# A change to a kernel

A Trainium2 kernel in Tile. Each change is traced through the code before it is run; then its result is given, and at the end why.

## The inputs

The reference program's inputs, by name, type and shape:

~~~text
x: float32 [4, 512, 256]
ctx_768: float32 [4, 512, 192]
L0_attn_conv_w: float32 [256, 1, 4]
L0_attn_conv_b: float32 [256]
L0_attn_qk_w: float32 [512, 256]
L0_attn_v_w: float32 [512, 256]
L0_attn_g_w: float32 [512, 256]
L0_attn_g_b: float32 [512]
L0_attn_o_w: float32 [256, 512]
L0_attn_ln_g: float32 [256]
L0_attn_ln_b: float32 [256]
L0_attn_freqs: float32 [16, 32]
L0_attn_gamma: float32 [16, 1, 1]
L0_xattn_Wq: float32 [256, 256]
L0_xattn_bq: float32 [256]
L0_xattn_Wk: float32 [192, 256]
L0_xattn_bk: float32 [256]
L0_xattn_Wv: float32 [192, 256]
L0_xattn_bv: float32 [256]
L0_xattn_Wo: float32 [256, 256]
L0_xattn_bo: float32 [256]
L0_ffn_gate_w: float32 [12, 256]
L0_ffn_expert_bias: float32 [12]
L0_ffn_w1: float32 [8, 512, 256]
L0_ffn_w2: float32 [8, 256, 512]
L1_attn_W_f: float32 [768, 256]
L1_attn_b_f: float32 [768]
L1_attn_W_down: float32 [256, 384]
L1_xattn_W_d2v: float32 [256, 192]
L1_xattn_b_d2v: float32 [256]
L1_xattn_W_img: float32 [256, 256]
L1_xattn_b_img: float32 [256]
L1_xattn_W_txt: float32 [256, 256]
L1_xattn_b_txt: float32 [256]
L1_xattn_W_att0: float32 [128, 256]
L1_xattn_b_att0: float32 [128]
L1_xattn_W_att1: float32 [128, 256]
L1_xattn_b_att1: float32 [128]
L1_xattn_W_f1: float32 [1024, 512]
L1_xattn_b_f1: float32 [1024]
L1_xattn_W_f2: float32 [256, 1024]
L1_xattn_b_f2: float32 [256]
L1_ffn_w_gate: float32 [8, 256]
L1_ffn_w_in: float32 [8, 1024, 256]
L1_ffn_w_out: float32 [8, 256, 1024]
~~~

## The kernel

This version passes the check below. Parts that the changes do not touch are left out, as marked.

~~~python
import math
from contextlib import ExitStack
import concourse.bass as bass
import concourse.tile as tile
from concourse import bass_isa, mybir
from concourse._compat import with_exitstack
from concourse.masks import make_identity
F32 = mybir.dt.float32
F32R = mybir.dt.float32r
BF16 = mybir.dt.bfloat16
I32 = mybir.dt.int32
AF = mybir.ActivationFunctionType
ALU = mybir.AluOpType
AX = mybir.AxisListType
PSUM = bass.MemoryType.PSUM
P = 128
NB = 4
T = 512
D = 256
N = NB * T
QT = T // P
NT = N // P
DC = D // P
EPS = 1e-5
PI_A = 6.28125
PI_B = 0.0019340515136718750
PI_C = 1.25566566566703841e-06
TWO_PI_INV = 0.15915494309189535
MAGIC = 12582912.0
FLT_MAX = 3.4028234663852886e38
CLAMP = 10000.0
class Kernel:
    def __init__(self, ctx, tc, a, out):
        self.ctx, self.tc, self.nc, self.a, self.out = ctx, tc, tc.nc, a, out
        nc = self.nc
        self.const = ctx.enter_context(tc.tile_pool(name="const", bufs=1))
        self.keep = ctx.enter_context(tc.tile_pool(name="keep", bufs=1))
        self.h_pool = ctx.enter_context(tc.tile_pool(name="h", bufs=2))
        self.small = ctx.enter_context(tc.tile_pool(name="small", bufs=4))
        self.open_psum()
        ctx.callback(self.close_psum)
        self.risks = self.keep.tile([P, 4 * NB], F32, name="risks")
        self.fine = self.keep.tile([P, NB], F32, name="fine")
        self.x = self.keep.tile([P, NT, D], F32, name="x_sb")
        for b in range(NB):
            nc.sync.dma_start(
                self.x[:, self.tiles(b), :],
                a["x"][b * T : (b + 1) * T, :].rearrange("(i p) d -> p i d", p=P),
            )
        self.ht = self.keep.tile([P, DC, N], F32, name="ht")
        self.ident = self.const.tile([P, P], F32, name="ident")
        make_identity(nc, self.ident)
        self.ones = self.const.tile([P, P], F32, name="ones_pp")
        nc.gpsimd.memset(self.ones, 1.0)
        self.magic = self.const.tile([P, 1], F32, name="magic")
        nc.gpsimd.memset(self.magic, MAGIC)
        self.by_head = self.const.tile([P, 4, 16], F32, name="by_head")
        self.spread = self.const.tile([16, 4, P], F32, name="spread")
        for t, pattern, cm in (
            (self.by_head, [[P, 4], [-32, 16]], 1),
            (self.spread, [[P, 4], [1, P]], -32),
        ):
            nc.gpsimd.memset(t, 1.0)
            nc.gpsimd.affine_select(
                out=t, in_=t, pattern=pattern, compare_op=ALU.is_ge, fill=0.0, base=0, channel_multiplier=cm
            )
            nc.gpsimd.affine_select(
                out=t,
                in_=t,
                pattern=[[-s, n] for s, n in pattern],
                compare_op=ALU.is_ge,
                fill=0.0,
                base=31,
                channel_multiplier=-cm,
            )
        self.sum_row = self.const.tile([P, 4, 16], F32, name="sum_row")
        nc.gpsimd.memset(self.sum_row, 0.0)
        nc.gpsimd.affine_select(
            out=self.sum_row,
            in_=self.sum_row,
            pattern=[[P, 4], [-32, 16]],
            compare_op=ALU.not_equal,
            fill=1.0,
            base=-16,
            channel_multiplier=1,
        )
        self.iota12 = self.const.tile([P, 12], F32, name="iota12")
        nc.gpsimd.iota(
            self.iota12, pattern=[[1, 12]], base=0, channel_multiplier=0, allow_small_or_imprecise_dtypes=True
        )
        self.iota12_up = self.const.tile([P, 12], F32, name="iota12_up")
        nc.vector.tensor_scalar_add(self.iota12_up, self.iota12, 64.0)
    def open_psum(self):
        self.psum = ExitStack()
        self.ps1 = self.psum.enter_context(self.tc.tile_pool(name="ps1", bufs=4, space=PSUM))
        self.ps2 = self.psum.enter_context(self.tc.tile_pool(name="ps2", bufs=2, space=PSUM))
    def close_psum(self):
        self.psum.close()
    @staticmethod
    def tiles(b):
        return slice(b * QT, (b + 1) * QT)
    @staticmethod
    def cols(b):
        return slice(b * T, (b + 1) * T)
    def load(self, pool, name, shape=None, src=None, eng=None):
        src = self.a[name] if src is None else src
        t = pool.tile(list(shape or src.shape), F32, name=f"{name}_sb")
        (eng or self.nc.sync).dma_start(t, src)
        return t
    def load_rows(self, pool, name, p=P):
        src = self.a[name]
        n, f = src.shape
        t = pool.tile([p, n // p, f], F32, name=f"{name}_sb")
        self.nc.sync.dma_start(t, src.rearrange("(c p) f -> p c f", p=p))
        return t
    def load_all(self, pool, name):
        src = self.a[name]
        t = pool.tile([P, src.shape[1]], F32, name=f"{name}_sb")
        self.nc.sync.dma_start(t, src.to_broadcast([P, src.shape[1]]))
        return t
    def bank(self, name):
        return self.ps1.tile([P, 512], F32, tag="bank", name=name)
    def pair(self, name):
        return self.ps2.tile([P, 2, 512], F32, tag="pair", name=name)
    def rstd(self, var, n):
        nc = self.nc
        v = self.small.tile([P, n], F32, tag="ln_v", name="ln_v")
        nc.vector.tensor_scalar_add(v, var, EPS)
        s = self.small.tile([P, n], F32, tag="ln_s", name="ln_s")
        nc.scalar.activation(s, v, AF.Sqrt)
        y = self.small.tile([P, n], F32, tag="ln_y", name="ln_y")
        nc.vector.reciprocal(y, s)
        u = self.small.tile([P, n], F32, tag="ln_u", name="ln_u")
# ... lines 134 to 136 left out
        r = self.small.tile([P, n], F32, tag="ln_r", name="ln_r")
        nc.vector.tensor_mul(r, y, u)
        return r
    def normed(self, dst, srcs):
        nc, n = self.nc, len(srcs)
        st = self.small.tile([P, n, nc.vector.BN_STATS_DIM], F32, tag="ln_st", name="ln_st")
        mv = self.small.tile([P, n, nc.vector.BN_AGGR_DIM], F32, tag="ln_mv", name="ln_mv")
        for i, s in enumerate(srcs):
            nc.vector.bn_stats(st[:, i, :], s)
            nc.vector.bn_aggr(mv[:, i, :], st[:, i, :])
        r = self.rstd(mv[:, :, 1], n)
        for i, s in enumerate(srcs):
            nc.vector.tensor_scalar(dst[:, i, :], s, mv[:, i, 0:1], r[:, i : i + 1], ALU.subtract, ALU.mult)
    def layer_norm(self, b):
        h = self.h_pool.tile([P, QT, D], F32, tag="h", name=f"h_{b}")
        self.normed(h, [self.x[:, t, :] for t in range(NT)[self.tiles(b)]])
        return h
    def turned(self, h, dst):
        nc = self.nc
        for c in range(DC):
            ps = self.bank("turn")
            for i in range(QT):
                nc.tensor.transpose(ps[:, i * P : (i + 1) * P], h[:, i, c * P : (c + 1) * P], self.ident)
            if c % 2:
                nc.scalar.copy(dst(c), ps)
            else:
                nc.vector.tensor_copy(dst(c), ps)
    def product(self, out, pairs):
        for i, (lhs_t, rhs) in enumerate(pairs):
            self.nc.tensor.matmul(out, lhs_t, rhs, start=(i == 0), stop=(i == len(pairs) - 1))
def l0_attn(k):
    nc, tc, a = k.nc, k.tc, k.a
    with tc.tile_pool(name="l0a_w", bufs=1) as wp, tc.tile_pool(name="l0a", bufs=2) as wk:
# ... lines 170 to 175 left out
        one_row = wp.tile([P, T], F32, name="one_row")
        nc.gpsimd.memset(one_row, 1.0)
        time = wp.tile([P, T], F32, name="time")
        nc.gpsimd.iota(time, pattern=[[1, T]], base=0, channel_multiplier=0, allow_small_or_imprecise_dtypes=True)
        cos = wp.tile([P, 4, T], F32, name="cos")
        for m in range(4):
            ang = wk.tile([P, T], F32, tag="t0", name=f"ang_{m}")
            nc.vector.tensor_scalar_mul(ang, time, freqs[:, m : m + 1])
            turns = wk.tile([P, T], F32, tag="t1", name=f"turns_{m}")
# ... lines 185 to 191 left out
        dec = wp.tile([16, 2, T], F32, name="dec")
        power = wp.tile([16, 10], F32, name="power")
# ... lines 194 to 201 left out
        decay = wp.tile([P, 4, 2, T], F32, name="decay")
# ... lines 203 to 207 left out
        for b in range(NB):
            h = k.layer_norm(b)
            hp = wk.tile([P, DC, T + 3], F32, tag="hp", name=f"hp_{b}")
            nc.gpsimd.memset(hp[:, :, 0:3], 0.0)
            k.turned(h, lambda c: hp[:, c, 3:])
            xc = wk.tile([P, DC, T], F32, tag="xc", name=f"xc_{b}")
# ... lines 214 to 221 left out
            q = wk.tile([P, 4, T + 1], F32, tag="q", name=f"q_{b}")
            nc.gpsimd.memset(q[:, :, 0:1], 0.0)
            vgd = wk.tile([P, 4, T], F32, tag="vgd", name=f"vgd_{b}")
            sq = wk.tile([P, 4, T], F32, tag="sq", name=f"sq_{b}", bufs=1)
            for m in range(4):
# ... lines 227 to 234 left out
                g = wk.tile([P, T], F32, tag="t0", name=f"g_{b}_{m}")
# ... lines 236 to 240 left out
            rn = wk.tile([16, T], F32, tag="rn", name=f"rn_{b}")
# ... lines 242 to 244 left out
            o = wk.tile([P, 4, T], F32, tag="o", name=f"o_{b}")
            for m in range(4):
# ... lines 247 to 249 left out
                term = wk.tile([P, T], F32, tag="t1", name=f"term_{b}_{m}")
                nc.gpsimd.tensor_add(term, q[:, m, 0:T], cos[:, m, :])
                nc.vector.tensor_mul(term, term, vgd[:, m, :])
                mem = wk.tile([P, T], F32, tag="t2", name=f"mem_{b}_{m}")
                nc.vector.tensor_tensor_scan(mem, one_row, term, 0.0, ALU.mult, ALU.add)
                qr = wk.tile([P, T], F32, tag="t3", name=f"qr_{b}_{m}")
# ... lines 256 to 261 left out
            y = wk.tile([P, QT, D], F32, tag="y", name=f"y_{b}")
# ... lines 263 to 268 left out
def l0_xattn_clamped(k):
    nc, tc = k.nc, k.tc
    with (
        tc.tile_pool(name="l0x_w", bufs=1) as wp,
        tc.tile_pool(name="l0x", bufs=2) as wk,
        tc.tile_pool(name="l0x_s", bufs=6) as sp,
    ):
# ... lines 276 to 280 left out
        mean_w = wp.tile([P, 1], F32, name="mean_w")
        nc.gpsimd.memset(mean_w, 1.0 / T)
        att = wp.tile([P, 4, N], F32, name="att")
        mean_v = wp.tile([P, NB * 4], F32, name="mean_v")
        nans = wp.tile([P, 2 * NB * 4], F32, name="nans")
        for b in range(NB):
# ... lines 287 to 291 left out
            ctx = wk.tile([96, 2, T], F32, tag="ctx", name=f"ctx_{b}")
            nc.sync.dma_start(ctx, k.a["ctxT"][:, k.cols(b)].rearrange("(c p) t -> p c t", p=96))
            qt = wk.tile([P, 4, T], F32, tag="qt", name=f"qt_{b}")
            kt = wk.tile([P, 4, T], F32, tag="kt", name=f"kt_{b}")
            for m in range(4):
# ... lines 297 to 303 left out
                for j, t in enumerate((qt, kt)):
                    is_nan = wk.tile([P, T], F32, tag="is_nan", name=f"is_nan_{b}_{m}_{j}")
# ... lines 306 to 308 left out
            v = wk.tile([P, QT, 16, 32], F32, tag="v", name=f"v_{b}")
# ... lines 310 to 326 left out
            for m in range(4):
                av = k.bank(f"av_{b}_{m}")
                for i in range(QT):
                    tag, cut = f"{b}_{m}_{i}", slice(i * P, (i + 1) * P)
                    top = sp.tile([P, 4], F32, tag="top", name=f"top_{tag}")
                    e = wk.tile([P, 4, T], F32, tag="e", name=f"e_{tag}")
# ... lines 333 to 343 left out
                    et = wk.tile([P, 4, QT, P], F32, tag="et", name=f"et_{tag}")
# ... lines 345 to 360 left out
            rs = wk.tile([16, T], F32, tag="rs", name=f"rs_{b}")
# ... lines 362 to 366 left out
        bad = k.small.tile([P, 1], F32, tag="bad", name="bad")
        nc.vector.tensor_reduce(bad, nans, AX.X, ALU.max)
        bad_all = k.small.tile([P, 1], F32, tag="bad", name="bad_all")
        nc.gpsimd.partition_all_reduce(bad_all, bad, P, bass_isa.ReduceOp.max)
        mask = k.small.tile([P, 1], I32, tag="mask", name="mask")
# ... lines 372 to 386 left out
def l0_xattn(k):
    nc, tc = k.nc, k.tc
    k.close_psum()
    with ExitStack() as es:
        pool = lambda n, bufs, **kw: es.enter_context(tc.tile_pool(name=n, bufs=bufs, **kw))
        wp, wk, sp = pool("l0x_w", 1), pool("l0x", 2), pool("l0x_s", 3)
        ps_misc, ps_s = pool("l0x_misc", 2, space=PSUM), pool("l0x_score", 3, space=PSUM)
        dram = pool("l0x_d", 3, space=bass.MemoryType.DRAM)
        def bank(name):
            return ps_misc.tile([P, 512], F32, tag="bank", name=name)
        w_o, w_v = k.load_rows(wp, "Wo"), k.load_rows(wp, "Wv", 96)
        b_o = k.load_all(wp, "bo")
        w, bias = {}, {}
        for n, p, scale in (("k", 96, 1.0), ("q", P, 0.25)):
            w[n] = wp.tile([p, 2, 256], F32, name=f"w_{n}")
            wide = wk.tile([P, 2, T], F32, tag="e", name=f"wide_{n}", bufs=12)[:p]
# ... lines 403 to 408 left out
            bias[n] = wp.tile([P, 2], F32, name=f"b_{n}")
# ... lines 410 to 414 left out
        v_bias = wp.tile([P, 4], F32, name="v_bias")
# ... lines 416 to 419 left out
        v_wide = wk.tile([P, 4, P], F32, tag="v_wide", name="v_wide", bufs=1)
        nc.vector.tensor_copy(v_wide, v_bias[:, :, None].to_broadcast([P, 4, P]))
        ps = bank("v_bias")
        k.product(ps[:, :D], [(v_wide[:, m, :], w_o[:, m, :]) for m in range(4)])
        nc.vector.tensor_add(b_o, b_o, ps[:, :D])
        weighed = [wp.tile([P, QT, 4, 32], F32, name=f"weighed_{j}") for j in range(2)]
# ... lines 426 to 428 left out
        def tokens(b):
            h = k.layer_norm(b)
            for c in range(DC):
                ps = bank("turn")
                for i in range(QT):
                    nc.tensor.transpose(ps[:, i * P : (i + 1) * P], h[:, i, c * P : (c + 1) * P], k.ident)
                nc.scalar.copy(k.ht[:, c, k.cols(b)], ps)
            xb = k.x[:, k.tiles(b), :]
            nc.gpsimd.tensor_add(xb, xb, b_o[:, None, :].to_broadcast([P, QT, D]))
        def values(b):
            ctx = ctxs[b] = wk.tile([96, 2, T], F32, tag="ctx", name=f"ctx_{b}")
            nc.sync.dma_start(ctx, k.a["ctxT"][:, k.cols(b)].rearrange("(c p) t -> p c t", p=96))
            v = vs[b] = wk.tile([P, QT, 16, 16], F32, tag="v", name=f"v_{b}")
            for j2 in range(0, QT, 2):
                ps = bank(f"v_{b}_{j2}").rearrange("p (i d) -> p i d", d=D)
                for j in range(2):
                    at = (j2 + j) * P
                    k.product(ps[:, j, :], [(ctx[:, c, at : at + P], w_v[:, c, :]) for c in range(2)])
                nc.scalar.copy(v[:, j2 : j2 + 2].rearrange("p i h d -> p i (h d)"), ps)
        def split(b, mc, n):
# ... lines 449 to 452 left out
            two = wk.tile([P, 2, T], F32R, tag=f"two_{n}", name=f"two_{n}_{b}_{mc}")
# ... lines 454 to 458 left out
            far = dram.tile([2, 16, 8, T], F32, tag=f"far_{n}", name=f"far_{n}_{b}_{mc}")
# ... lines 460 to 462 left out
        def gather(b, mc):
            far_k, far_q = fars["k", b, mc], fars["q", b, mc]
            key = wk.tile([P, 4, T], F32R, tag="key", name=f"key_{b}_{mc}")
            query = wk.tile([P, 4, T], F32R, tag="query", name=f"query_{b}_{mc}")
# ... lines 467 to 477 left out
        def exponents(u, p, j):
# ... lines 479 to 481 left out
            if (p, j) == (0, 0):
                tops_of_unit[u] = sp.tile([P, QT, 4], F32, tag="tops", name=f"tops_{u}")
            ps = ps_s.tile([P, 2, T], F32, tag="score", name=f"score_{u}_{p}_{j}")
# ... lines 485 to 491 left out
            e = es_of[u, p, j] = wk.tile([P, 2, T], F32, tag="e", name=f"e_{u}_{p}_{j}", bufs=12)
            for i in range(2):
                nc.scalar.activation(e[:, i, :], ps[:, i, :], AF.Exp, bias=top[:, i : i + 1])
        def weigh(u):
# ... lines 496 to 498 left out
            low = sp.tile([P, 4], F32, tag="low", name=f"low_{u}")
# ... lines 500 to 502 left out
            least = sp.tile([4, 1], F32, tag="least", name=f"least_{u}")
            nc.vector.tensor_reduce(least, ps[:4, :P], AX.X, ALU.min)
            diag = sp.tile([4, 4], F32, tag="diag", name=f"diag_{u}")
            nc.vector.tensor_scalar_mul(diag, k.ident[:4, :4], least)
            k.product(ps[:, P : P + 4], [(k.ones[:4, :], diag)])
            behind = sp.tile([P, QT, 4], F32, tag="behind", name=f"behind_{u}")
# ... lines 509 to 532 left out
        def share(b):
            att = atts[b]
            far = dram.tile([4, 4, T], F32, tag="far_sum", name=f"far_sum_{b}")
            nc.sync.dma_start(far, att[16:P:32])
            inverse = sp.tile([P, 64], F32, tag="inverse", name=f"inverse_{b}")
            flat = "a b (c t) -> (a b c) t"
            nc.sync.dma_start(inverse, far.rearrange(flat, t=64))
            fine = sp.tile([P, 64], F32, tag="fine", name=f"fine_{b}")
            nc.vector.tensor_scalar(fine, inverse, 1e-20, None, ALU.is_gt)
            nc.vector.tensor_reduce(k.fine[:, b : b + 1], fine, AX.X, ALU.min)
            nc.vector.tensor_scalar_max(inverse, inverse, 1e-30)
            nc.vector.reciprocal(inverse, inverse)
            back = dram.tile([4, 4, T], F32, tag="far_inverse", name=f"far_inverse_{b}")
            nc.sync.dma_start(back.rearrange(flat, t=64), inverse)
            shares = wk.tile([P, 4, T], F32, tag="shares", name=f"shares_{b}", bufs=1)
            for r in range(4):
                nc.sync.dma_start(
                    shares[32 * r : 32 * r + 32], back[r : r + 1].to_broadcast([32, 4, T])
                )
            nc.gpsimd.tensor_mul(att, att, shares)
        def project(b, i2):
            att = atts[b]
            ps = bank(f"xo_{b}_{i2}").rearrange("p (i d) -> p i d", d=D)
            for i in range(2):
                at = (i2 + i) * P
                k.product(ps[:, i, :], [(att[:, m, at : at + P], w_o[:, m, :]) for m in range(4)])
            t = b * QT + i2
            nc.vector.tensor_add(k.x[:, t : t + 2, :], k.x[:, t : t + 2, :], ps)
        values(0)
# ... lines 562 to 569 left out
        for u in range(units + 1):
            b, m = divmod(u, 4)
            if m == 0 and b < NB:
                atts[b] = wk.tile([P, 4, T], F32, tag="att", name=f"att_{b}")
            then = {n: [] for n in range(8)}
            if u:
                then[1].append(lambda: weigh(u - 1))
                then[3].append(lambda: gather_values(u - 1, (0, 1)))
                then[5].append(lambda: gather_values(u - 1, (2, 3)))
                if m == 0:
                    then[5].append(lambda: share(b - 1))
            if 1 <= b < NB and m == 2:
                then[0].append(lambda: project(b - 1, 0))
                then[2].append(lambda: project(b - 1, 2))
            if b + 1 < NB:
                if m == 0:
                    then[2].append(lambda: values(b + 1))
                    then[6].append(lambda: tokens(b + 1))
                elif m == 1:
                    then[2].append(lambda: split(b + 1, 0, "k"))
                    then[4].append(lambda: split(b + 1, 0, "q"))
                elif m == 2:
                    then[0].append(lambda: gather(b + 1, 0))
                    then[4].append(lambda: split(b + 1, 1, "k"))
                    then[6].append(lambda: split(b + 1, 1, "q"))
            if m == 0 and 1 <= b < NB:
                then[0].append(lambda: gather(b, 1))
            for n in range(8):
                if u < units:
                    exponents(u, n // 4, n % 4)
                for step in then[n]:
                    step()
        for i2 in (0, 2):
            project(NB - 1, i2)
    k.open_psum()
def top_two(k, lg, n):
    nc, small = k.nc, k.small
    wide = [P, QT, n]
    def spread(t):
        return t[:, :, None].to_broadcast(wide)
    iota = k.iota12[:, None, :n].to_broadcast(wide)
    iota_up = k.iota12_up[:, None, :n].to_broadcast(wide)
    left = lg
    tops, picks = [], []
    for which in range(2):
        top = small.tile([P, QT], F32, tag=f"top{which}", name=f"top{which}")
        nc.vector.tensor_reduce(top, left, AX.X, ALU.max)
        at = small.tile(wide, F32, tag="tt_at", name="tt_at")
        nc.vector.tensor_tensor(at, left, spread(top), ALU.is_equal)
        nc.vector.scalar_tensor_tensor(at, at, -64.0, iota_up, ALU.mult, ALU.add)
        first = small.tile([P, QT], F32, tag="tt_first", name="tt_first")
        nc.vector.tensor_reduce(first, at, AX.X, ALU.min)
        pick = small.tile(wide, F32, tag=f"pick{which}", name=f"pick{which}")
        nc.vector.tensor_tensor(pick, iota, spread(first), ALU.is_equal)
        if which == 0:
            cap = small.tile(wide, F32, tag="tt_cap", name="tt_cap")
            nc.vector.tensor_scalar(cap, pick, -2.0, 1.0, ALU.mult, ALU.add)
            left = small.tile(wide, F32, tag="tt_left", name="tt_left")
            nc.vector.scalar_tensor_tensor(left, cap, FLT_MAX, lg, ALU.mult, ALU.min)
        tops.append(top)
        picks.append(pick)
    gap = small.tile([P, QT], F32, tag="tt_gap", name="tt_gap")
    nc.vector.tensor_sub(gap, tops[0], tops[1])
    share = small.tile([P, 2, QT], F32, tag="tt_share", name="tt_share")
    for which, sign in enumerate((1.0, -1.0)):
        nc.scalar.activation(share[:, which, :], gap, AF.Sigmoid, scale=sign)
        nc.vector.tensor_mul(picks[which], picks[which], spread(share[:, which, :]))
    w = small.tile(wide, F32, tag="tt_w", name="tt_w", bufs=NB)
    nc.vector.tensor_add(w, picks[0], picks[1])
    return w
def gate(k, b, ht, w_gate, bias, n):
    nc = k.nc
    ps = k.bank(f"gate_{b}")[:, : QT * n].rearrange("p (i e) -> p i e", e=n)
    for i in range(QT):
        at = b * T + i * P
        k.product(ps[:, i, :], [(ht[:, c, at : at + P], w_gate[:, c, :]) for c in range(DC)])
    lg = k.small.tile([P, QT, n], F32, tag="lg", name=f"lg_{b}")
    if bias is None:
        nc.vector.tensor_copy(lg, ps)
    else:
        nc.vector.tensor_add(lg, ps, bias[:, None, :].to_broadcast([P, QT, n]))
    return top_two(k, lg, n)
def l0_ffn(k):
    nc, tc = k.nc, k.tc
    with tc.tile_pool(name="l0f_w", bufs=1) as wp, tc.tile_pool(name="l0f", bufs=2) as wk:
        w_gate, b_gate = k.load_rows(wp, "gate_wT"), k.load_all(wp, "gate_b")
        gates = []
        for b in range(NB):
            h = k.layer_norm(b)
            k.turned(h, lambda c: k.ht[:, c, k.cols(b)])
            w = gate(k, b, k.ht, w_gate, b_gate, 12)
            gates.append(w)
            zero = k.small.tile([P, QT], F32, tag="zero", name=f"zero_{b}")
            nc.vector.tensor_reduce(zero, w[:, :, 8:], AX.X, ALU.add)
            for i in range(QT):
                xt = k.x[:, b * QT + i, :]
                nc.vector.scalar_tensor_tensor(xt, h[:, i, :], zero[:, i : i + 1], xt, ALU.mult, ALU.add)
        for e in range(8):
            w1 = wk.tile([P, DC, 512], F32, tag="w1", name=f"w1_{e}")
            nc.sync.dma_start(w1, k.a["w1T"][e].rearrange("(c p) f -> p c f", p=P))
            w2 = wk.tile([P, 4, D], F32, tag="w2", name=f"w2_{e}")
            nc.sync.dma_start(w2, k.a["w2T"][e].rearrange("(c p) f -> p c f", p=P))
            for b in range(NB):
                act = wk.tile([P, 4, T], F32, tag="act", name=f"act_{e}_{b}")
                for f in range(4):
                    ps = k.bank(f"f1_{e}_{b}_{f}")
                    k.product(ps, [(w1[:, c, f * P : (f + 1) * P], k.ht[:, c, k.cols(b)]) for c in range(DC)])
                    nc.scalar.activation(act[:, f, :], ps, AF.Silu)
                ps = k.pair(f"f2_{e}_{b}").rearrange("p a (i d) -> p (a i) d", d=D)
                for i in range(QT):
                    k.product(ps[:, i, :], [(act[:, f, i * P : (i + 1) * P], w2[:, f, :]) for f in range(4)])
                    xt = k.x[:, b * QT + i, :]
                    nc.vector.scalar_tensor_tensor(xt, ps[:, i, :], gates[b][:, i, e : e + 1], xt, ALU.mult, ALU.add)
def l1_attn(k):
    nc, tc = k.nc, k.tc
    with tc.tile_pool(name="l1a_w", bufs=1) as wp, tc.tile_pool(name="l1a", bufs=2) as wk:
        w_f, w_down = k.load_rows(wp, "W_fT"), k.load_rows(wp, "W_downT")
        b_f = k.load(wp, "b_f")
        neg_b = wp.tile([P, 6], F32, name="neg_b")
        nc.vector.tensor_scalar_mul(neg_b, b_f, -1.0)
        for b in range(NB):
            h = k.layer_norm(b)
            k.turned(h, lambda c: k.ht[:, c, k.cols(b)])
            state = wk.tile([P, 3, T], F32, tag="state", name=f"state_{b}")
            for m in range(3):
                ps = k.pair(f"f_{b}_{m}")
                for j in range(2):
                    cut = slice((3 * j + m) * P, (3 * j + m + 1) * P)
                    k.product(ps[:, j, :], [(w_f[:, c, cut], k.ht[:, c, k.cols(b)]) for c in range(DC)])
                z = wk.tile([P, T], F32, tag="z", name=f"z_{b}_{m}")
                nc.scalar.activation(z, ps[:, 0, :], AF.Sigmoid, bias=b_f[:, m : m + 1])
                fade = wk.tile([P, T], F32, tag="fade", name=f"fade_{b}_{m}")
                nc.scalar.activation(fade, ps[:, 0, :], AF.Sigmoid, bias=neg_b[:, m : m + 1], scale=-1.0)
                g = wk.tile([P, T], F32, tag="g", name=f"g1_{b}_{m}")
                nc.scalar.activation(g, ps[:, 1, :], AF.Sigmoid, bias=b_f[:, 3 + m : 4 + m])
                up = wk.tile([P, T], F32, tag="up", name=f"up_{b}_{m}")
                nc.vector.tensor_scalar(up, ps[:, 1, :], b_f[:, 3 + m : 4 + m], 0.0, ALU.add, ALU.max)
                nc.vector.scalar_tensor_tensor(g, g, 0.5, up, ALU.min, ALU.add)
                nc.gpsimd.tensor_mul(g, g, z)
                nc.vector.tensor_tensor_scan(state[:, m, :], fade, g, 0.5, ALU.mult, ALU.add)
            ps = k.pair(f"down_{b}").rearrange("p a (i d) -> p (a i) d", d=D)
            for i in range(QT):
                k.product(ps[:, i, :], [(state[:, m, i * P : (i + 1) * P], w_down[:, m, :]) for m in range(3)])
            xb = k.x[:, k.tiles(b), :]
            nc.vector.tensor_add(xb, xb, ps)
class Ternary:
    def __init__(self, k, pool, tmp, name, p=P):
# ... lines 717 to 719 left out
        w = tmp.tile([p, c, fo], F32, tag="w", name=f"{name}_sb")
        nc.sync.dma_start(w, k.a[name].rearrange("(c p) f -> p c f", p=p))
        total = k.small.tile([p, 1], F32, tag="w_sum", name=f"{name}_sum")
        nc.vector.tensor_reduce(total, w, AX.XY, ALU.add, apply_absolute_value=True)
        ps = k.bank(f"{name}_total")
        k.product(ps[:, 0:1], [(k.ones[:p, :], total)])
        self.scale = pool.tile([P, 1], F32, name=f"{name}_scale")
        nc.vector.tensor_scalar(self.scale, ps[:, 0:1], 1.0 / (fi * fo), 1e-5, ALU.mult, ALU.max)
        half = k.small.tile([P, 2], F32, tag="w_half", name=f"{name}_half")
        nc.vector.tensor_scalar_mul(half[:, 0:1], self.scale, 0.5)
        nc.vector.tensor_scalar_mul(half[:, 1:2], self.scale, -0.5)
        low = tmp.tile([p, c, fo], BF16, tag="low", name=f"{name}_low")
        nc.vector.tensor_scalar(low, w, half[:p, 1:2], None, ALU.is_lt)
        self.q = pool.tile([p, c, fo], BF16, name=f"{name}_q")
        flat = "p c f -> p (c f)"
# ... lines 735 to 737 left out
class Steps:
    def __init__(self, k, tops, pool, name):
        nc = k.nc
        self.k = k
        one = k.small.tile([P, 1], F32, tag="st_one", name=f"{name}_one")
        nc.vector.tensor_reduce(one, tops, AX.X, ALU.max)
        top = k.small.tile([P, 1], F32, tag="st_top", name=f"{name}_top")
        nc.gpsimd.partition_all_reduce(top, one, P, bass_isa.ReduceOp.max)
        self.step = pool.tile([P, 1], F32, name=f"{name}_step")
        nc.vector.tensor_scalar(self.step, top, 1e-8, 1.0 / 127.0, ALU.max, ALU.mult)
        self.inverse = pool.tile([P, 1], F32, name=f"{name}_inverse")
        nc.vector.reciprocal(self.inverse, self.step)
    def quantize(self, dst, src, tmp, on_act=False):
        nc, p = self.k.nc, src.shape[0]
        t = tmp.tile(list(src.shape), F32, tag="q_tmp", name="q_tmp")
        if on_act:
            nc.scalar.activation(t, src, AF.Identity, scale=self.inverse[:p], bias=self.k.magic[:p])
        else:
            nc.vector.tensor_scalar(t, src, self.inverse[:p], MAGIC, ALU.mult, ALU.add)
        nc.vector.tensor_scalar_sub(dst, t, MAGIC)
    def scale_with(self, weight, pool, name):
        s = pool.tile([P, 1], F32, name=name)
        self.k.nc.vector.tensor_mul(s, weight.scale, self.step)
        return s
def greatest(k, dst, src):
    k.nc.vector.tensor_reduce(dst, src, AX.X, ALU.max, apply_absolute_value=True)
def l1_images(k):
    nc, tc = k.nc, k.tc
    late = k.late = k.ctx.enter_context(tc.tile_pool(name="late", bufs=1))
    with tc.tile_pool(name="l1i_w", bufs=2) as tw:
# ... lines 768 to 773 left out
    k.img_mean = late.tile([P, DC, NB], F32, name="img_mean")
    k.q_cat = late.tile([P, DC, N], BF16, name="q_cat")
    k.folded = late.tile([P, DC, 8, D], F32, name="folded")
    k.keys = ExitStack()
    kp = k.keys.enter_context(tc.tile_pool(name="keys", bufs=1))
    k.key_t = [kp.tile([P, N], F32, name=f"key_t{n}") for n in range(2)]
    k.key = [kp.tile([P, NT, P], F32, name=f"key{n}") for n in range(2)]
    with tc.tile_pool(name="l1i", bufs=1) as wp, tc.tile_pool(name="l1i_t", bufs=2) as wk:
# ... lines 782 to 784 left out
        tops = wp.tile([P, 2 * NB], F32, name="ctx_tops")
        nc.vector.memset(tops, 0.0)
        ctx = wk.tile([96, 2, N], F32, tag="wide", name="ctx_all")
# ... lines 788 to 793 left out
        steps = Steps(k, tops, wp, "ctx")
        q_ctx = wk.tile([96, 2, N], BF16, tag="q", name="q_ctx")
# ... lines 796 to 799 left out
        q_vis = wk.tile([P, DC, N], BF16, tag="q", name="q_vis")
# ... lines 801 to 807 left out
        q_img = wk.tile([P, DC, N], BF16, tag="q", name="q_img")
# ... lines 809 to 828 left out
def linear_t(k, pool, name, weight, q, scale, bias):
    out = pool.tile([P, DC, N], F32, tag="wide", name=f"{name}_t")
    chunks = weight.q.shape[1]
    for b in range(NB):
        for m in range(DC):
            ps = k.bank(f"{name}_{b}_{m}")
            k.product(
                ps, [(weight.q[:, c, m * P : (m + 1) * P], q[:, c, k.cols(b)]) for c in range(chunks)]
            )
            k.nc.vector.tensor_scalar(out[:, m, k.cols(b)], ps, scale, bias[:, m : m + 1], ALU.mult, ALU.add)
    return out
def tops_of(k, pool, name, t, extra=0):
    tops = pool.tile([P, DC * NB + extra], F32, name=name)
    for b in range(NB):
        for c in range(DC):
            at = DC * b + c
            greatest(k, tops[:, at : at + 1], t[:, c, k.cols(b)])
    return tops
def l1_xattn(k):
    nc, tc, late = k.nc, k.tc, k.late
    with (
        tc.tile_pool(name="l1x_a", bufs=1) as wp,
        tc.tile_pool(name="l1x_t", bufs=2) as wk,
        tc.tile_pool(name="l1x_s", bufs=6) as sp,
    ):
# ... lines 854 to 861 left out
        q_txt = wp.tile([P, DC, N], BF16, name="q_txt")
# ... lines 863 to 865 left out
        for n in range(2):
            for b in range(NB):
                halves = wk.tile([P, T], F32, tag="halves", name=f"halves_{n}_{b}")
                nc.gpsimd.tensor_add(halves, fused[:, 0, k.cols(b)], fused[:, 1, k.cols(b)])
                et = wk.tile([P, QT, T], F32, tag="et", name=f"bet_{n}_{b}")
                for i2 in range(0, QT, 2):
                    sc = k.pair(f"bsc_{n}_{b}_{i2}")
                    top = sp.tile([P, 2], F32, tag="btop", name=f"btop_{n}_{b}_{i2}")
# ... lines 874 to 878 left out
                    for i in range(2):
                        e = wk.tile([P, T], F32, tag="be", name=f"be_{n}_{b}_{i2 + i}", bufs=4)
                        total = sp.tile([P, 1], F32, tag="btotal", name=f"btotal_{n}_{b}_{i2 + i}")
# ... lines 882 to 901 left out
        q_mean = wp.tile([P, DC, NB], BF16, name="q_mean")
# ... lines 903 to 906 left out
        mean_part = late.tile([P, 8, NB], F32, name="mean_part")
        ps = k.bank("mean_part")[:, : 8 * NB].rearrange("p (f b) -> p f b", b=NB)
# ... lines 909 to 916 left out
    with tc.tile_pool(name="l1x_h", bufs=1) as wh, tc.tile_pool(name="l1x_u", bufs=2) as wk:
        hid = wh.tile([P, 8, N], F32, name="hid")
        tops = wh.tile([P, 8 * NB], F32, name="hid_tops")
        for b in range(NB):
            for f in range(8):
# ... lines 922 to 926 left out
                nc.scalar.activation(ht, ps, AF.Relu, scale=f1_scale, bias=mean_part[:, f, b : b + 1])
                greatest(k, tops[:, 8 * b + f : 8 * b + f + 1], ht)
        steps = Steps(k, tops, wh, "hid")
        f2_scale = steps.scale_with(k.w_f2, wh, "f2_scale")
        for b in range(NB):
            q_hid = wk.tile([P, 8, T], BF16, tag="q_hid", name=f"q_hid_{b}")
            for f2 in range(0, 8, 2):
                cut = slice(f2, f2 + 2)
                steps.quantize(q_hid[:, cut, :], hid[:, cut, k.cols(b)], wk, on_act=f2 % 4)
            ps = k.pair(f"bf2_{b}").rearrange("p a (i d) -> p (a i) d", d=D)
            for i in range(QT):
                at = slice(i * P, (i + 1) * P)
                k.product(ps[:, i, :], [(q_hid[:, f, at], k.w_f2.q[:, f, :]) for f in range(8)])
            xb = k.x[:, k.tiles(b), :]
            nc.vector.scalar_tensor_tensor(xb, ps, f2_scale, xb, ALU.mult, ALU.add)
def l1_fold(k):
    nc, tc = k.nc, k.tc
    with tc.tile_pool(name="l1f_w", bufs=2) as wk:
        for e in range(8):
            w_in = wk.tile([P, 8, D], F32, tag="w_in", name=f"w_in_{e}")
            nc.sync.dma_start(w_in, k.a["w_in"][e].rearrange("(c p) d -> p c d", p=P))
            w_out = wk.tile([P, 8, D], F32, tag="w_out", name=f"w_out_{e}")
            nc.sync.dma_start(w_out, k.a["w_outT"][e].rearrange("(c p) d -> p c d", p=P))
            ps = k.bank(f"fold_{e}").rearrange("p (c d) -> p c d", d=D)
            for c in range(DC):
                k.product(ps[:, c, :], [(w_in[:, j, c * P : (c + 1) * P], w_out[:, j, :]) for j in range(8)])
            nc.scalar.copy(k.folded[:, :, e, :], ps)
def l1_ffn(k):
    nc, tc = k.nc, k.tc
    with tc.tile_pool(name="l1f", bufs=1) as wp:
        w_gate = k.load_rows(wp, "w_gateT")
        for b in range(NB):
            h = k.layer_norm(b)
            k.turned(h, lambda c: k.ht[:, c, k.cols(b)])
            w = gate(k, b, k.ht, w_gate, None, 8)
            for i in range(QT):
                at = b * T + i * P
                xt = k.x[:, b * QT + i, :]
                for e4 in range(0, 8, 4):
                    ps = k.pair(f"y_{b}_{i}_{e4}").rearrange("p a (e d) -> p (a e) d", d=D)
                    for e2 in range(0, 4, 2):
                        k.product(
                            ps[:, e2 : e2 + 2, :],
                            [
                                (k.ht[:, c, at : at + P], k.folded[:, c, e4 + e2 : e4 + e2 + 2, :])
                                for c in range(DC)
                            ],
                        )
                    for e in range(4):
                        nc.vector.scalar_tensor_tensor(
                            xt, ps[:, e, :], w[:, i, e4 + e : e4 + e + 1], xt, ALU.mult, ALU.add
                        )
            nc.sync.dma_start(
                k.out[b * T : (b + 1) * T, :].rearrange("(i p) d -> p i d", p=P), k.x[:, k.tiles(b), :]
            )
SAFE = CLAMP - 200.0
def settle(k, flag):
    nc = k.nc
    bad = k.small.tile([P, 3], F32, tag="bad", name="bad")
    nc.vector.tensor_reduce(bad[:, 0:1], k.risks, AX.X, ALU.max)
    nc.vector.tensor_scalar(bad[:, 0:1], bad[:, 0:1], SAFE, None, ALU.is_gt)
    nc.vector.tensor_reduce(bad[:, 1:2], k.fine, AX.X, ALU.min)
    nc.vector.tensor_scalar(bad[:, 1:2], bad[:, 1:2], 0.5, None, ALU.is_lt)
    nc.vector.tensor_max(bad[:, 2:3], bad[:, 0:1], bad[:, 1:2])
    all_bad = k.small.tile([P, 1], F32, tag="all_bad", name="all_bad")
    nc.gpsimd.partition_all_reduce(all_bad, bad[:, 2:3], P, bass_isa.ReduceOp.max)
    nc.vector.tensor_copy(flag, all_bad[0:1, :])
FAST = [l0_attn, l0_xattn, l1_images, l1_fold, l0_ffn, l1_attn, l1_xattn, l1_ffn]
GENERAL = [l0_attn, l0_xattn_clamped, l1_images, l1_fold, l0_ffn, l1_attn, l1_xattn, l1_ffn]
@with_exitstack
def decoder(ctx: ExitStack, tc: tile.TileContext, a, out):
    nc = tc.nc
    flags = ctx.enter_context(tc.tile_pool(name="flags", bufs=1))
    flag = flags.tile([1, 1], I32, name="flag")
    with ExitStack() as own:
        k = Kernel(own, tc, a, out)
        for layer in FAST:
            layer(k)
            if layer is l0_xattn:
                settle(k, flag)
    again = nc.values_load(flag[0:1, 0:1], min_val=0, max_val=1)
    with tc.If(again > 0), ExitStack() as own:
        k = Kernel(own, tc, a, out)
        for layer in GENERAL:
            layer(k)
def _arrays(v):
    import numpy as np
    def by_part(w, n=P):
        return w.reshape(-1, n).T
    def by_heads(w):
        wide = np.zeros((w.shape[0], 16, 32), w.dtype)
        wide[:, :, :16] = w.reshape(-1, 16, 16)
        return wide.reshape(-1, 512)
    def row(w):
        return w.reshape(1, -1)
    got = {
        "x": v["x"].reshape(N, D),
        "conv_w": v["L0_attn_conv_w"].reshape(DC, P, 4).transpose(1, 0, 2),
# ... lines 1025 to 1029 left out
        "o_wT": v["L0_attn_o_w"].T,
        "ln_g": row(v["L0_attn_ln_g"]),
        "ln_b": row(v["L0_attn_ln_b"]),
        "freqs": by_part(v["L0_attn_freqs"]),
        "gamma": v["L0_attn_gamma"].reshape(16, 1),
        "ctxT": v["ctx_768"].reshape(N, 192).T,
        "Wq": by_heads(v["L0_xattn_Wq"]),
        "bq": by_part(by_heads(row(v["L0_xattn_bq"]))),
        "Wk": by_heads(v["L0_xattn_Wk"]),
        "bk": by_part(by_heads(row(v["L0_xattn_bk"]))),
        "Wv": v["L0_xattn_Wv"],
        "bv": row(v["L0_xattn_bv"]),
        "Wo": by_heads(v["L0_xattn_Wo"].T).T,
        "bo": row(v["L0_xattn_bo"]),
        "gate_wT": v["L0_ffn_gate_w"].T,
        "gate_b": row(v["L0_ffn_expert_bias"]),
        "w1T": v["L0_ffn_w1"].transpose(0, 2, 1),
        "w2T": v["L0_ffn_w2"].transpose(0, 2, 1),
        "W_fT": v["L1_attn_W_f"].T,
        "b_f": by_part(v["L1_attn_b_f"]),
# ... lines 1050 to 1057 left out
        "b_att0": by_part(v["L1_xattn_b_att0"]),
        "b_att0_row": row(v["L1_xattn_b_att0"]),
        "W_att1T": v["L1_xattn_W_att1"].T,
        "b_att1": by_part(v["L1_xattn_b_att1"]),
        "b_att1_row": row(v["L1_xattn_b_att1"]),
        "W_f1T": v["L1_xattn_W_f1"].T,
        "b_f1": by_part(v["L1_xattn_b_f1"]),
        "W_f2T": v["L1_xattn_W_f2"].T,
        "b_f2": row(v["L1_xattn_b_f2"]),
        "w_gateT": v["L1_ffn_w_gate"].T,
        "w_in": v["L1_ffn_w_in"],
# ... lines 1069 to 1071 left out
def _program(arrays):
    import concourse.bacc as bacc
    nc = bacc.Bacc("TRN2", target_bir_lowering=False, num_devices=1)
    a = {
        n: nc.dram_tensor(f"in_{n}", w.shape, mybir.dt.from_np(w.dtype), kind="ExternalInput").ap()
        for n, w in arrays.items()
    }
    out = nc.dram_tensor("out", (N, D), F32, kind="ExternalOutput").ap()
    with tile.TileContext(nc) as tc:
        decoder(tc, a, out)
    return nc
def kernel(**inputs):
    import numpy as np
    from concourse.bass_utils import run_bass_kernel_spmd
    arrays = _arrays({n: np.asarray(w) for n, w in inputs.items()})
    nc = _program(arrays)
    r = run_bass_kernel_spmd(nc, [{f"in_{n}": w for n, w in arrays.items()}], core_ids=[0])
    return r.results[0]["out"].reshape(NB, T, D)
~~~

## The check

Each version is built for the chip and then run in the instruction-level simulator with its race detector on. The run must end, and the outputs must be finite and agree with the reference within bounds. A version can fail by a data race, a semaphore race, a deadlock, NaN or inf, wrong values, a read of memory that it has not written, or a refusal by the build. The simulator fills memory that was never written with NaN and refuses most reads of bytes that still belong to an earlier tile. Tile gives a tile its slot at its first write; tiles of one tag take their slots in the order in which the code first writes them, while other ready work may be reordered; a deadlock over slots is found when the kernel is built.

## Change 1, to the kernel above

~~~diff
--- before.py
+++ after.py
@@ -41,6 +41,14 @@
         ctx.callback(self.close_psum)
         self.risks = self.keep.tile([P, 4 * NB], F32, name="risks")
         self.fine = self.keep.tile([P, NB], F32, name="fine")
+        self.most = self.keep.tile([P, 1], F32, name="most")
+        self.rows = self.keep.tile([P, 2, NT], I32, name="rows")
+        self.shares = self.keep.tile([P, 2, NT], F32, name="shares")
+        self.fence = self.keep.tile([1, 1], F32, name="fence")
+        self.puts = []
+        self.table = ctx.enter_context(tc.tile_pool(name="table", bufs=1, space=bass.MemoryType.DRAM)).tile(
+            [STAY + 2 * N, D], F32, name="table"
+        )
         self.x = self.keep.tile([P, NT, D], F32, name="x_sb")
         for b in range(NB):
             nc.sync.dma_start(
@@ -602,7 +610,7 @@
         for i2 in (0, 2):
             project(NB - 1, i2)
     k.open_psum()
-def top_two(k, lg, n):
+def top_two(k, lg, n, shares=None):
     nc, small = k.nc, k.small
     wide = [P, QT, n]
     def spread(t):
@@ -630,25 +638,180 @@
         picks.append(pick)
     gap = small.tile([P, QT], F32, tag="tt_gap", name="tt_gap")
     nc.vector.tensor_sub(gap, tops[0], tops[1])
-    share = small.tile([P, 2, QT], F32, tag="tt_share", name="tt_share")
+    share = shares
+    if shares is None:
+        share = small.tile([P, 2, QT], F32, tag="tt_share", name="tt_share")
     for which, sign in enumerate((1.0, -1.0)):
         nc.scalar.activation(share[:, which, :], gap, AF.Sigmoid, scale=sign)
-        nc.vector.tensor_mul(picks[which], picks[which], spread(share[:, which, :]))
+        if shares is None:
+            nc.vector.tensor_mul(picks[which], picks[which], spread(share[:, which, :]))
+    if shares is not None:
+        return picks
     w = small.tile(wide, F32, tag="tt_w", name="tt_w", bufs=NB)
     nc.vector.tensor_add(w, picks[0], picks[1])
     return w
-def gate(k, b, ht, w_gate, bias, n):
+def gate(k, b, ht, w_gate, bias, n, shares=None, first=None):
     nc = k.nc
     ps = k.bank(f"gate_{b}")[:, : QT * n].rearrange("p (i e) -> p i e", e=n)
     for i in range(QT):
-        at = b * T + i * P
+        at = (b * T if first is None else first) + i * P
         k.product(ps[:, i, :], [(ht[:, c, at : at + P], w_gate[:, c, :]) for c in range(DC)])
     lg = k.small.tile([P, QT, n], F32, tag="lg", name=f"lg_{b}")
     if bias is None:
         nc.vector.tensor_copy(lg, ps)
     else:
         nc.vector.tensor_add(lg, ps, bias[:, None, :].to_broadcast([P, QT, n]))
-    return top_two(k, lg, n)
+    return top_two(k, lg, n, shares)
+ROOM = 640
+STAY = 8 * ROOM
+def blank(k):
+    zeros = k.const.tile([P, D], F32, name="zeros")
+    k.nc.gpsimd.memset(zeros, 0.0)
+    n = (STAY + 2 * N) // P
+    k.nc.sync.dma_start(
+        k.table.rearrange("(i p) d -> p i d", p=P), zeros[:, None, :].to_broadcast([P, n, D])
+    )
+def l0_gate(k):
+    nc, tc = k.nc, k.tc
+    with tc.tile_pool(name="l0g", bufs=1) as wp, tc.tile_pool(name="l0g_t", bufs=2) as wk:
+        w_gate, b_gate = k.load_rows(wp, "gate_wT"), k.load_all(wp, "gate_b")
+        before = wp.tile([P, P], F32, name="before")
+        nc.gpsimd.affine_select(
+            out=before, in_=k.ones, pattern=[[1, P]], compare_op=ALU.is_gt, fill=0.0, base=0, channel_multiplier=-1
+        )
+        stay = wp.tile([P, 2, NT], F32, name="stay")
+        nc.gpsimd.iota(
+            stay,
+            pattern=[[N, 2], [P, NT]],
+            base=STAY,
+            channel_multiplier=1,
+            allow_small_or_imprecise_dtypes=True,
+        )
+        start = wp.tile([P, 12], F32, name="start")
+        nc.vector.tensor_scalar_mul(start, k.iota12, float(ROOM))
+        limit = wp.tile([P, 12], F32, name="limit")
+        nc.vector.tensor_scalar_add(limit, start, float(ROOM))
+        nc.vector.memset(limit[:, 8:], 0.0)
+        carry = start
+        for b in range(NB):
+            h = wp.tile([P, QT, D], F32, name=f"gh_{b}")
+            k.normed(h, [k.x[:, t, :] for t in range(NT)[k.tiles(b)]])
+            ht = wk.tile([P, DC, T], F32, tag="ht", name=f"ght_{b}")
+            k.turned(h, lambda c: ht[:, c, :])
+            picks = gate(k, b, ht, w_gate, b_gate, 12, k.shares[:, :, k.tiles(b)], first=0)
+            both = wk.tile([P, QT, 12], F32, tag="both", name=f"both_{b}")
+            nc.vector.tensor_add(both, picks[0], picks[1])
+            flat = both.rearrange("p i e -> p (i e)")
+            ps = k.bank(f"ranks_{b}")
+            n = QT * 12
+            k.product(ps[:, :n], [(before, flat)])
+            k.product(ps[:, n : 2 * n], [(k.ones, flat)])
+            upto = wk.tile([P, QT + 1, 12], F32, tag="upto", name=f"upto_{b}")
+            nc.vector.tensor_copy(upto[:, 0, :], carry)
+            for i in range(QT):
+                nc.vector.tensor_add(upto[:, i + 1, :], upto[:, i, :], ps[:, n + 12 * i : n + 12 * (i + 1)])
+            carry = upto[:, QT, :]
+            rank = wk.tile([P, QT, 12], F32, tag="rank", name=f"rank_{b}")
+            nc.vector.tensor_add(rank, upto[:, :QT, :], ps[:, :n].rearrange("p (i e) -> p i e", e=12))
+            fits = wk.tile([P, QT, 12], F32, tag="fits", name=f"fits_{b}")
+            nc.vector.tensor_tensor(fits, rank, limit[:, None, :].to_broadcast([P, QT, 12]), ALU.is_lt)
+            for which in range(2):
+                at = wk.tile([P, QT, 12], F32, tag="at", name=f"at_{b}_{which}")
+                nc.vector.tensor_mul(at, rank, picks[which])
+                row = wk.tile([P, QT], F32, tag="row", name=f"row_{b}_{which}")
+                nc.vector.tensor_reduce(row, at, AX.X, ALU.add)
+                works = wk.tile([P, QT], F32, tag="works", name=f"works_{b}_{which}")
+                nc.vector.tensor_mul(at, fits, picks[which])
+                nc.vector.tensor_reduce(works, at, AX.X, ALU.add)
+                own = stay[:, which, k.tiles(b)]
+                nc.vector.tensor_sub(row, row, own)
+                nc.vector.tensor_mul(row, row, works)
+                nc.vector.tensor_add(row, row, own)
+                nc.vector.tensor_copy(k.rows[:, which, k.tiles(b)], row)
+            for i in range(QT):
+                for which in range(2):
+                    t = b * QT + i
+                    put = nc.gpsimd.indirect_dma_start(
+                        out=k.table,
+                        out_offset=bass.IndirectOffsetOnAxis(ap=k.rows[:, which, t : t + 1], axis=0),
+                        in_=h[:, i, :],
+                        in_offset=None,
+                    )
+                    k.puts.append(put)
+                    if len(k.puts) > 1:
+                        tc.declare_no_dep(put.ins, group="puts", reason="distinct rows")
+                    tc.add_to_no_dep_group("puts", put.ins)
+        nc.vector.tensor_sub(carry, carry, start)
+        nc.vector.tensor_reduce(k.most, carry[:, :8], AX.X, ALU.max)
+        fence = nc.gpsimd.memset(k.fence, 0.0)
+        for put in k.puts:
+            tc.add_manual_dep(
+                fence.ins,
+                put.ins.name,
+                mybir.DependencyInfo(mybir.DependencyClass.Sync, mybir.DependencyReason.DATA),
+                reason="all rows are put",
+            )
+        tc.declare_fence(fence.ins, group="puts")
+def l0_experts(k):
+    nc, tc = k.nc, k.tc
+    rt = ROOM // P
+    half = ROOM // 2
+    with tc.tile_pool(name="l0e", bufs=2) as wk:
+        turned = {}
+        def take(e):
+            w1 = wk.tile([P, DC, 512], F32, tag="w1", name=f"sw1_{e}")
+            nc.sync.dma_start(w1, k.a["w1T"][e].rearrange("(c p) f -> p c f", p=P))
+            w2 = wk.tile([P, 4, D], F32, tag="w2", name=f"sw2_{e}")
+            nc.sync.dma_start(w2, k.a["w2T"][e].rearrange("(c p) f -> p c f", p=P))
+            rows = wk.tile([P, rt, D], F32, tag="rows", name=f"rows_{e}")
+            nc.sync.dma_start(rows, k.table[e * ROOM : (e + 1) * ROOM, :].rearrange("(i p) d -> p i d", p=P))
+            ht = wk.tile([P, DC, ROOM], F32, tag="eht", name=f"eht_{e}")
+            for c in range(DC):
+                ps = k.bank(f"eturn_{e}_{c}")
+                for i in range(4):
+                    nc.tensor.transpose(ps[:, i * P : (i + 1) * P], rows[:, i, c * P : (c + 1) * P], k.ident)
+                nc.vector.tensor_copy(ht[:, c, : 4 * P], ps)
+            ps = k.bank(f"eturn_{e}_rest")
+            for c in range(DC):
+                nc.tensor.transpose(ps[:, c * P : (c + 1) * P], rows[:, 4, c * P : (c + 1) * P], k.ident)
+            nc.vector.tensor_copy(ht[:, :, 4 * P :], ps[:, : DC * P].rearrange("p (c t) -> p c t", t=P))
+            turned[e] = w1, w2, ht
+        take(0)
+        for e in range(8):
+            w1, w2, ht = turned[e]
+            act = wk.tile([P, 4, ROOM], F32, tag="eact", name=f"eact_{e}")
+            for f in range(4):
+                ps = k.pair(f"ef1_{e}_{f}")
+                for j in range(2):
+                    cut = slice(j * half, (j + 1) * half)
+                    k.product(
+                        ps[:, j, :half], [(w1[:, c, f * P : (f + 1) * P], ht[:, c, cut]) for c in range(DC)]
+                    )
+                nc.scalar.activation(act[:, f, :].rearrange("p (j t) -> p j t", j=2), ps[:, :, :half], AF.Silu)
+            if e < 7:
+                take(e + 1)
+            y = wk.tile([P, rt, D], F32, tag="ey", name=f"ey_{e}")
+            for i2 in range(0, rt, 2):
+                ps = k.bank(f"ef2_{e}_{i2}").rearrange("p (i d) -> p i d", d=D)
+                n = min(2, rt - i2)
+                for i in range(n):
+                    cut = slice((i2 + i) * P, (i2 + i + 1) * P)
+                    k.product(ps[:, i, :], [(act[:, f, cut], w2[:, f, :]) for f in range(4)])
+                nc.vector.tensor_copy(y[:, i2 : i2 + n, :], ps[:, :n, :])
+            nc.sync.dma_start(k.table[e * ROOM : (e + 1) * ROOM, :].rearrange("(i p) d -> p i d", p=P), y)
+        for t in range(NT):
+            xt = k.x[:, t, :]
+            for which in range(2):
+                got = wk.tile([P, D], F32, tag="got", name=f"got_{t}_{which}", bufs=8)
+                nc.gpsimd.indirect_dma_start(
+                    out=got,
+                    out_offset=None,
+                    in_=k.table,
+                    in_offset=bass.IndirectOffsetOnAxis(ap=k.rows[:, which, t : t + 1], axis=0),
+                )
+                nc.vector.scalar_tensor_tensor(
+                    xt, got, k.shares[:, which, t : t + 1], xt, ALU.mult, ALU.add
+                )
 def l0_ffn(k):
     nc, tc = k.nc, k.tc
     with tc.tile_pool(name="l0f_w", bufs=1) as wp, tc.tile_pool(name="l0f", bufs=2) as wk:
@@ -988,10 +1151,12 @@
     nc.vector.tensor_reduce(bad[:, 1:2], k.fine, AX.X, ALU.min)
     nc.vector.tensor_scalar(bad[:, 1:2], bad[:, 1:2], 0.5, None, ALU.is_lt)
     nc.vector.tensor_max(bad[:, 2:3], bad[:, 0:1], bad[:, 1:2])
+    nc.vector.tensor_scalar(bad[:, 0:1], k.most, float(ROOM), None, ALU.is_gt)
+    nc.vector.tensor_max(bad[:, 2:3], bad[:, 2:3], bad[:, 0:1])
     all_bad = k.small.tile([P, 1], F32, tag="all_bad", name="all_bad")
     nc.gpsimd.partition_all_reduce(all_bad, bad[:, 2:3], P, bass_isa.ReduceOp.max)
     nc.vector.tensor_copy(flag, all_bad[0:1, :])
-FAST = [l0_attn, l0_xattn, l1_images, l1_fold, l0_ffn, l1_attn, l1_xattn, l1_ffn]
+FAST = [blank, l0_attn, l0_xattn, l0_gate, l1_images, l1_fold, l0_experts, l1_attn, l1_xattn, l1_ffn]
 GENERAL = [l0_attn, l0_xattn_clamped, l1_images, l1_fold, l0_ffn, l1_attn, l1_xattn, l1_ffn]
 @with_exitstack
 def decoder(ctx: ExitStack, tc: tile.TileContext, a, out):
@@ -1002,7 +1167,7 @@
         k = Kernel(own, tc, a, out)
         for layer in FAST:
             layer(k)
-            if layer is l0_xattn:
+            if layer is l0_experts:
                 settle(k, flag)
     again = nc.values_load(flag[0:1, 0:1], min_val=0, max_val=1)
     with tc.If(again > 0), ExitStack() as own:
~~~

### Trace

1. The hunks in order.
   - `__init__`: adds `most`, `rows` (I32 [P,2,16]), `shares`, `fence` and the list `puts`, and a DRAM tile `table` of 5120+4096=9216 rows by 256.
   - `top_two`, `gate`: gain `shares` and `first`, and can return `picks`.
   - `blank`: adds `zeros` (1 KiB) and one DMA over the table.
   - `l0_gate`: ranks tokens, makes row numbers, scatters 32 times, then fences.
   - `l0_experts`: per expert a 640-row load, two products and a store, then 32 gathers.
   - `settle`: adds a test of `most`. FAST gets the new order, and `settle` runs after `l0_experts`.

2. Names and pools. `STAY` and `ROOM` are module globals read when the constructor runs, so their late definition is harmless. The table pool opens after PSUM, and `k.close_psum()` in `l0_xattn` closes PSUM while the DRAM pool stays open. Do the two nest? They are pools of different memories, so neither can hold the other's space. Whether the builder demands one global nesting is not shown.

3. Does the blanking cover the table? n=9216/128=72, and `(i p) d -> p i d` gives [128,72,256], the source repeating `zeros` with step 0. A repeated source is allowed for a DMA; the destination names each element once. Outer dimension 128 gives k=16 and about 576 descriptors per engine, far below 65,535. `zeros` is memset first, and Tile sees that dependency.

4. `top_two` with shares. `k.shares[:, :, tiles(b)]` is [P,2,4], and `share[:, which, :]` matches `gap` [P,4]. Both columns are written for every b. The picks stay one-hot because the multiplication is skipped. Tags pick0 and pick1 have four slots and one tile per b. The old caller has `shares=None`, keeping its path. With `first=0` the gate reads the local `ht` at 0, 128, 256, 384, inside T=512.

5. Ranks. `before` keeps 1 where j-p>0, so as lhsT it gives token j the number of earlier partitions: p=0 gets 0, p=127 gets up to 127. n=48, and the products occupy columns 0:48 and 48:96 of one bank. Does the second start flag damage the first sum? It clears written-bits, not data, as the Trainium skill's PSUM page says, and the first group is a single finished matmul. The 0/1 sums are exact. Each Vector add takes one input from PSUM, within the rule of one.

6. Carry. `start` is 0, 640, ..., 7040. b=0: upto[0]=start and upto[i+1] adds tile i's totals; carry=upto[:,4]. b=1 copies it to the other slot. b=2 reuses slot 0 only after b=1 copied its carry and b=0's rank was formed, both earlier reads. b=3 ends; subtracting `start` leaves counts, and `most` takes experts 0 to 7. No wait circle arises.

7. Are all destination rows distinct? For expert e<8, rank lies in [640e, 640e+count), and `limit`=640(e+1) cuts it. For e≥8 the limit is 0, so `works`=0. Then row=(rank-own)*works+own. With works=1 this is rank; otherwise own=5120+2048*which+128t+p, at most 9215. All are integers below 2^24 and exact in F32 before the I32 copy. A token's two picks differ, and the `which` regions differ, so no row repeats. The DMA page's warning about repeated scatter indices does not apply.

8. Order of scatters. Put 0 has no exemption and follows the blank write. Puts 1 to 31 are exempt only against group "puts". Can put 1 overtake the blanking? If the tracker keeps the blank as a writer, the dependency remains; if put 0 replaced it, the Pool queue has already waited at put 0. An earlier issue of put 1 would need blanking still to be pending after `l0_attn` and `l0_xattn`. Among themselves the puts write distinct rows. How the race detector views two exempt scatters naming the whole table is not shown.

9. Does anything read the table before all puts land? The `fence` memset gets a Sync dependency on every name in `k.puts`, all 32, then `declare_fence` names the group. `rows_0` reads the table afterwards through that fence. The issuing queue alone would not order DMA data, so this closure rests on a completion wait, which the Sync class asks for. `gh_b` are four separate tiles released after their accessors, the scatters included; `k.rows` columns are not rewritten.

10. Expert loop. e=0: `take(0)` loads w1, w2 and five row tiles. Transposes fill a bank with 4×128 columns per c, then the remainder bank with 2×128; `ht[:, :, 512:]` is [P,2,128], so all 640 columns are written. f1 has two products of N=320, one in each bank of a pair, and Silu reads [P,2,320] into a 640-wide view. `take(1)` comes before f2 of e=0, and uses the second slots. At e=3, `take(4)` needs w2 of expert 2, whose f2 reads were issued in the previous trip. e=7 takes nothing. f2 at i2=0,2,4 has n=2,2,1; `ps[:, :n]` avoids the unwritten half. PSUM is 4+2×2=8 banks. No slot cycle follows.

11. Stores and gathers. `y_e` goes to rows 640e to 640e+639, after its own load by data dependence; `rows_{e+1}` touches another range. Every gather names the whole table, so it follows all eight stores. Stayed rows hold h, and share*h matches the old `zero` term for experts 8 to 11. An expert row gives share*y, matching the old weighted sum. An overflowing token adds finite h and makes `most` > 640, so the flag selects the general path. Unused rows hold zeros, and Silu(0) is 0, so no NaN from unwritten memory enters. `got` has eight slots and each is read once by the add.

12. `settle`. The new line overwrites `bad[:,0:1]` after the max read it, a hazard Tile tracks, and the new max lands in column 2. `risks` and `fine` persist in `keep`. `k.ht` is no longer written here, but `l1_attn` writes it itself before reading. GENERAL leaves the new keep tiles unused, and `l0_ffn` takes the default arguments.

13. Space. `l0e` takes 2×(4+4+5+5+10+5)+8=74 KiB against 32 for `l0f`, while `late` and `keys` (32 KiB) are open. `x` and `ht` take 32, `h` 8, and `q_cat` with `folded` 24. The ternary weights in `late` stand in lines left out of `l1_images`, so the total cannot be formed. It could be high.

14. Weighing. No printed line gives a certain fault. The riskiest new access is the unordered scatter followed by the `rows_0` load. It is closed by the distinct rows of step 7 and by `fence` depending on every put. What remains is the space at `l0_experts` and the builder's handling of exempt scatters. The forecast is a pass.

Verdict before the run: it passes the check (chance of passing: 76 in 100).

### Result

The version passed the check. It also gave the right result on a Trainium2 chip.

## Why change 1 passed

A near version deadlocked:

~~~text
DeadlockException: Deadlock detected!
Tile h_2_3464 (needed by I-3487, InstTensorScalarPtr from kernel.py::157) is waiting for a slot of tag 'h' of pool 'h' (bufs=2); all of that tag's slots are held by h_0_3196, h_1_3330.
Tile W_att0T_sb_3773 (needed by I-3774, InstDMACopy from kernel.py::877) is waiting for a slot of tag 'w' of pool 'l1i_w' (bufs=2); all of that tag's slots are held by W_d2vT_sb_3743, W_imgT_sb_3758.
If the tiles on a line above must be live at the same time, raise bufs= for their tag or give some of them another tag.
  line 1245, in kernel: nc = _program(arrays)
  line 1238, in _program: with tile.TileContext(nc) as tc:
~~~

From that version to this one:

~~~diff
--- before.py
+++ after.py
@@ -668,7 +668,7 @@
     zeros = k.const.tile([P, D], F32, name="zeros")
     k.nc.gpsimd.memset(zeros, 0.0)
-    n = STAY // P
+    n = (STAY + 2 * N) // P
     k.nc.sync.dma_start(
-        k.table[:STAY, :].rearrange("(i p) d -> p i d", p=P), zeros[:, None, :].to_broadcast([P, n, D])
+        k.table.rearrange("(i p) d -> p i d", p=P), zeros[:, None, :].to_broadcast([P, n, D])
     )
 def l0_gate(k):
@@ -690,7 +690,11 @@
         start = wp.tile([P, 12], F32, name="start")
         nc.vector.tensor_scalar_mul(start, k.iota12, float(ROOM))
+        limit = wp.tile([P, 12], F32, name="limit")
+        nc.vector.tensor_scalar_add(limit, start, float(ROOM))
+        nc.vector.memset(limit[:, 8:], 0.0)
         carry = start
         for b in range(NB):
-            h = k.layer_norm(b)
+            h = wp.tile([P, QT, D], F32, name=f"gh_{b}")
+            k.normed(h, [k.x[:, t, :] for t in range(NT)[k.tiles(b)]])
             ht = wk.tile([P, DC, T], F32, tag="ht", name=f"ght_{b}")
             k.turned(h, lambda c: ht[:, c, :])
@@ -710,4 +714,6 @@
             rank = wk.tile([P, QT, 12], F32, tag="rank", name=f"rank_{b}")
             nc.vector.tensor_add(rank, upto[:, :QT, :], ps[:, :n].rearrange("p (i e) -> p i e", e=12))
+            fits = wk.tile([P, QT, 12], F32, tag="fits", name=f"fits_{b}")
+            nc.vector.tensor_tensor(fits, rank, limit[:, None, :].to_broadcast([P, QT, 12]), ALU.is_lt)
             for which in range(2):
                 at = wk.tile([P, QT, 12], F32, tag="at", name=f"at_{b}_{which}")
@@ -716,5 +722,6 @@
                 nc.vector.tensor_reduce(row, at, AX.X, ALU.add)
                 works = wk.tile([P, QT], F32, tag="works", name=f"works_{b}_{which}")
-                nc.vector.tensor_reduce(works, picks[which][:, :, :8], AX.X, ALU.add)
+                nc.vector.tensor_mul(at, fits, picks[which])
+                nc.vector.tensor_reduce(works, at, AX.X, ALU.add)
                 own = stay[:, which, k.tiles(b)]
                 nc.vector.tensor_sub(row, row, own)
~~~

The place nearest to breaking was the life of the layer-normed tile that the scatters read. The near version took it with `h = k.layer_norm(b)`, from pool `h` with bufs=2. Its message says `h_2_3464` waits while `h_0_3196` and `h_1_3330` hold both slots. A tile is released only after all its accessors, and here those include eight `indirect_dma_start` calls per b with `in_=h[:, i, :]`.

The passing version writes `h = wp.tile([P, QT, D], F32, name=f"gh_{b}")`: four distinct names, 4 KiB each, so no b asks for an earlier b's slot. `k.normed` fills them with the same arithmetic.

The message does not say what kept the two holders unreleased. Likely the scatters, tied together by the no-dep group and the fence, could not release their sources in time. The `l1i_w` line, in code this diff leaves alone, is likely a consequence.

The deciding rule, that a third tile of a two-slot tag needs a release, comes from the message. Row safety rests on the code: `fits` keeps ranks below `limit`, and the `stay` rows are distinct. The near version deadlocked while building, so its rows were not run.

The trace in hindsight. Step 9 decided it: it names the fence's dependency on all 32 puts and that "`gh_b` are four separate tiles released after their accessors", which closes the slot risk, though it never tests a two-slot tag. Recounted and right: 9216 rows, 576 descriptors, highest row 9215, 8 banks, 74 KiB against 32. Step 8's queue argument about put 1 was a guess, and step 13 rested on left-out lines of `l1_images`. The build settles the space and pool-nesting doubts; the simulator's pass settles its detector's view of the exempt scatters, and the chip gave the right result.

To carry over: when scatters exempted from mutual ordering and joined by one fence read tiles made in a loop, count the slots of the source tag against the loop's trips.
